# A change to a kernel

A Trainium2 kernel in raw Bass. Each change is traced through the code before it is run; then its result is given, and at the end why.

## The inputs

From the reference program:

~~~python
kernel_name = 'mk_seq_preln_d2_jaxref_r8_08bd29'
~~~

The reference program's inputs, by name, type and shape:

~~~text
L0_attn_x: float32 [4, 512, 128]
L0_attn_w_qkv: float32 [128, 384]
L0_attn_scale: float32 [16, 1, 1]
L0_attn_w_out: float32 [128, 128]
L0_attn_b_out: float32 [128]
L0_ffn_router_w: float32 [128, 16]
L0_ffn_router_b: float32 [16]
L0_ffn_w1: float32 [16, 128, 256]
L0_ffn_b1: float32 [16, 256]
L0_ffn_w2: float32 [16, 256, 128]
L0_ffn_b2: float32 [16, 128]
L1_attn_W_attn: float32 [3072, 128]
L1_attn_b_attn: float32 [3072]
L1_attn_W_proj: float32 [128, 1024]
L1_attn_b_proj: float32 [128]
L1_ffn_w_router: float32 [128, 8]
L1_ffn_w1: float32 [8, 128, 512]
L1_ffn_b1: float32 [8, 512]
L1_ffn_w2: float32 [8, 512, 128]
L1_ffn_b2: float32 [8, 128]
~~~

## The kernel

This version passes the check below. Parts that the changes do not touch are left out, as marked.

~~~python
import math
from contextlib import ExitStack
import numpy as np
import concourse.bass as bass
from concourse import mybir
F32 = mybir.dt.float32
F32R = mybir.dt.float32r
I32 = mybir.dt.int32
BF16 = mybir.dt.bfloat16
U32 = mybir.dt.uint32
ALU = mybir.AluOpType
ACT = mybir.ActivationFunctionType
AX = mybir.AxisListType
P = 128
EPS = 1e-5
MASKED = 1e37
FLOOR = 1e36
TAKEN = -3e38
SENTINEL = 1e37
# ... lines 20 to 27 left out
class Steps:
    def __init__(self, it, per, before=0, per_trip=None):
        self.per, self.n = per, 0
        self.ranked, self.adj = {}, {}
        self.base = it * (per if per_trip is None else per_trip) + before
    def count(self, ins):
# ... lines 34 to 38 left out
def build(nc, a, out):
    B, N, C = a["x"].shape
    NT = N // P
    T = B * NT
    H = 16
    D1 = a["wv1"].shape[1] // H
    TOT = P * NT * (NT + 1) // 2
    OFF = [P * i * (i + 1) // 2 for i in range(NT)]
# ... lines 47 to 50 left out
    with ExitStack() as ctx:
# ... lines 52 to 60 left out
        rneg = sb("rneg", [P, N])
        causal = sb("causal", [P, N])
# ... lines 63 to 102 left out
        with nc.Block() as block:
# ... lines 104 to 110 left out
            def _(act):
                for dst, src in SCALE_LOADS:
                    act.dma_start(dst[:], src).then_inc(scales_loaded, 16)
            @block.gpsimd
            def _(pool):
# ... lines 116 to 120 left out
                last = slice(N - P, N)
# ... lines 122 to 125 left out
                select(strict[:], ALU.is_gt, 0.0, 0, -1, 1)
                select(notdiag[:], ALU.not_equal, 0.0, 0, 1, -1)
                select(rneg[:, last], ALU.is_gt, 0.0, 0, 1, -1)
                select(causal[:, last], ALU.is_ge, -MASKED, 0, 1, -1)
# ... lines 130 to 133 left out
        def attention0():
            UNITS = 4
            PER = H // UNITS
            NU = B * UNITS
            ITEMS = PER * NT
            NS = NU * ITEMS
            LAG = 22
            PV_LAG = LAG + 7
            PR = 12
# ... lines 143 to 145 left out
            def fills_at(s):
# ... lines 147 to 149 left out
                if p == 1 and u == 0 and 2 <= b <= B + 1:
                    out.append(("out", b - 2))
                if p == 1 and u == 2 and 1 <= b <= B:
                    out.append(("y", b - 1))
                if p == 1 and u == 3 and b + 1 < B:
                    out.append(("x", b + 1))
                if p == 3 and 1 <= U <= NU:
                    out.append(("m", U - 1))
                if p == 5 and u == 1 and b < B:
                    out.append(("v", b))
                if p == 7 and U + 1 < NU:
                    out.append(("q", U + 1))
                if p == 11 and U + 1 < NU:
                    out.append(("k", U + 1))
                if p == 15 and 2 <= U < NU + 2:
                    out.append(("o", U - 2))
                return out
            NSTEP = NS + 5 * ITEMS
            FIRST = [("x", 0), ("q", 0), ("k", 0)]
# ... lines 169 to 171 left out
            for use in FIRST + [f for s in range(NSTEP) for f in fills_at(s)]:
                fill_no[use] = len(order)
                order.append(use)
# ... lines 175 to 178 left out
            with ExitStack() as at:
                def sbt(name, shape, dt=F32):
                    return at.enter_context(nc.sbuf_tensor(f"{name}_0", shape, dt))
# ... lines 182 to 187 left out
                rs = sbt("rs", [P, T])
                xn = sbt("xn", [P, NT, C])
                xb = sbt("xb", [P, N])
# ... lines 191 to 195 left out
                high = sbt("high", [P, 2, N], F32R)
                q1 = sbt("q1", [P, 2, N], F32R)
                q2 = sbt("q2", [P, 2, N], F32R)
                kst = sbt("kst", [P, 3, N], F32R)
                top = sbt("top", [P, 2, NT, PER])
                mm = sbt("mm", [P, 2, NT, P])
                pT = sbt("pT", [P, PR, N])
                v_aug = sbt("v_aug", [P, 2, NT, H, VW])
                o_sb = sbt("o_sb", [P, 2, N])
# ... lines 205 to 207 left out
                yt = sbt("yt", [P, N])
# ... lines 209 to 213 left out
                preset = s_("preset")
# ... lines 215 to 241 left out
                def pe_fill(pe, use):
# ... lines 243 to 249 left out
                    elif kind == "q":
                        pe.wait_ge(f_act, act_no["x", n // UNITS])
                        mm_ = pe.matmul(bank[:], wq[:, n % UNITS, :], xb[:], start=True, stop=True)
                    elif kind == "k":
                        pe.wait_ge(f_act, act_no["x", n // UNITS])
                        mm_ = pe.matmul(bank[:], wk[:, n % UNITS, :], xb[:], start=True, stop=True)
                    elif kind == "v":
# ... lines 257 to 260 left out
                    elif kind == "m":
# ... lines 262 to 264 left out
                    elif kind == "o":
# ... lines 266 to 268 left out
                    elif kind == "y":
# ... lines 270 to 278 left out
                def pe_mask(pe, a):
                    U, j = divmod(a, ITEMS)
                    i, g = divmod(j, PER)
                    K = P * (i + 1)
# ... lines 283 to 286 left out
                    pe.matmul(s_bank[a % 4][:, K - P:K], ident_b[:], (pen_rest if i else pen_top)[:], start=True,
                              stop=False, skip_group_check=True)
                def pe_score(pe, a):
                    U, j = divmod(a, ITEMS)
                    i, g = divmod(j, PER)
                    K = P * (i + 1)
                    rows = slice(32 * g, 32 * g + 32)
                    pe.matmul(s_bank[a % 4][:, 0:K], q1[rows, U % 2, i * P:K], kst[rows, U % 3, 0:K], start=False, stop=True,
                              skip_group_check=True).then_inc(scored, 1)
                def pe_shift(pe, c):
                    U, j = divmod(c, ITEMS)
                    kb, g = divmod(j, PER)
                    W = N - P * kb
                    rows = slice(32 * g, 32 * g + 32)
# ... lines 301 to 304 left out
                    pe.matmul(e_bank[c % 2][:, 0:W], kst[rows, U % 3, kb * P:(kb + 1) * P], q2[rows, U % 2, kb * P:N],
                              start=True, stop=True).then_inc(shifted, 1)
                def pe_pv(pe, r):
                    U, kb = divmod(r, NT)
                    b, u = divmod(U, UNITS)
                    pe.wait_ge(cleared, r + 1)
                    if kb == 0:
                        pe.wait_ge(f_act, act_no["v", b])
                        if U >= 1:
                            pe.wait_ge(o_copied, U)
                    for g in range(PER):
                        mm_ = pe.matmul(o_bank[32 * g:32 * g + VW, kb * P:N], v_aug[:, b % 2, kb, PER * u + g, :],
                                        pT[:, (PER * r + g) % PR, 0:N - kb * P], start=(kb == 0), stop=(kb == NT - 1),
                                        skip_group_check=True)
                    mm_.then_inc(pv_done, 1)
                def pe_program(pe):
                    pe.wait_ge(w_loaded[0], 64)
                    pe.wait_ge(preset, PRESETS)
                    for use in FIRST:
                        pe_fill(pe, use)
                    for s0 in range(0, NSTEP, 2):
                        both = (s0, s0 + 1)
                        for s in both:
                            if s < NS:
                                pe_mask(pe, s)
                        for s in both:
                            if s < NS:
                                pe_score(pe, s)
                            if LAG <= s < NS + LAG:
                                pe_shift(pe, s - LAG)
                        for s in both:
                            if s >= PV_LAG and (s - PV_LAG) % NT == 0 and s - PV_LAG < NS:
                                pe_pv(pe, (s - PV_LAG) // NT)
                            for use in fills_at(s):
                                pe_fill(pe, use)
                def dve_stats(dve, c, tiles):
                    t = slice(tiles[0], tiles[-1] + 1)
# ... lines 342 to 348 left out
                def dve_invert_root(dve, c, part, t, done=None):
                    dve.wait_ge(root_ready, part + 1)
                    c.count(dve.reciprocal(rs[:, t], sd[:, t]).then_inc(dve_step, 1))
# ... lines 352 to 354 left out
                def dve_norm(dve):
                    for i in range(NT):
                        ins = dve.tensor_scalar(xn[:, i, :], x_tok[:, i, :], mv[:, i, 0:1], rs[:, i:i + 1],
                                                ALU.subtract, ALU.mult)
                    ins.then_inc(xn_ready, 1)
                def dve_drain(dve, use):
# ... lines 361 to 366 left out
                    if kind == "q":
                        if n >= 2:
                            dve.wait_ge(f_dve, dve_no["m", n - 2])
                        ins = dve.scalar_tensor_tensor(out=q1[:, n % 2, :], in0=bank[:],
                                                       scalar=bq[:, n % UNITS:n % UNITS + 1],
                                                       in1=high[:, 0, :].bitcast(F32), op0=ALU.mult, op1=ALU.add)
                    elif kind == "k":
                        if n >= 3:
                            dve.wait_ge(shifted, ITEMS * (n - 2))
                        ins = dve.scalar_tensor_tensor(out=kst[:, n % 3, :], in0=bank[:], scalar=rowmask[:, 4:5],
                                                       in1=high[:, 1, :].bitcast(F32), op0=ALU.mult, op1=ALU.add)
                    elif kind == "m":
                        if n >= 2:
                            dve.wait_ge(shifted, ITEMS * (n - 1))
                        ins = dve.tensor_tensor(q2[:, n % 2, :], bank[:], q1[:, n % 2, :].bitcast(F32), ALU.add)
                    elif kind == "o":
# ... lines 383 to 391 left out
                        ins = dve.tensor_tensor(dst, o4[:, :, :, 0:D0],
                                                inv[:].unsqueeze(3).to_broadcast([P, NT, PER, D0]), ALU.mult)
                    else:
                        dve.wait_ge(x_biased, n + 1)
                        xs = x_tok[:, n * NT:(n + 1) * NT, :]
                        ins = dve.tensor_tensor(xs, xs, bank[:].rearrange("p (i c) -> p i c", c=C), ALU.add)
                    ins.then_inc(f_dve, 1)
                def dve_max(dve, a):
                    U, j = divmod(a, ITEMS)
                    i, g = divmod(j, PER)
                    K = P * (i + 1)
# ... lines 403 to 405 left out
                    dve.tensor_reduce(top[:, U % 2, i, g:g + 2], psum[:, a % 4:a % 4 + 2, 0:K], AX.X, ALU.max).then_inc(reduced, 1)
                def dve_program(dve):
# ... lines 408 to 410 left out
                    dve_invert_root(dve, c, 0, slice(0, NT))
                    dve_norm(dve)
                    dve_stats(dve, c, range(NT, T))
                    dve_invert_root(dve, c, 1, slice(NT, T), inverted)
                    c.close()
                    dve.wait_ge(scales_ready, 3)
                    dve.wait_ge(preset, PRESETS)
                    for use in FIRST:
# ... lines 419 to 421 left out
                    for s in range(NSTEP + 1):
# ... lines 423 to 425 left out
                        if s < NS and s % 2 == 0:
# ... lines 427 to 430 left out
                def act_drain(act, use):
                    kind, n = use
                    bank = f_bank
                    act.wait_ge(filled, fill_no[use] + 1)
                    if kind == "x":
                        ins = act.activation(xb[:], bank[:], ACT.Copy)
                    elif kind == "q":
                        if n:
                            act.wait_ge(f_dve, dve_no["q", n - 1])
                        ins = act.activation(high[:, 0, :], bank[:], ACT.Identity, bias=zero[:],
                                             scale=sq[:, n % UNITS:n % UNITS + 1])
                    elif kind == "k":
                        if n:
                            act.wait_ge(f_dve, dve_no["k", n - 1])
                        ins = act.activation(high[:, 1, :], bank[:], ACT.Identity, bias=rowmask[:, 3:4],
                                             scale=rowmask[:, 2:3])
                    elif kind == "v":
                        if n >= 2:
                            act.wait_ge(pv_done, (n - 1) * UNITS * NT)
                        ins = act.activation(v_aug[:, n % 2, :, :, 0:D0],
                                             bank[:].rearrange("p (i h d) -> p i h d", h=H, d=D0), ACT.Copy)
                    else:
                        if n:
                            act.wait_ge(filled, fill_no["out", n - 1] + 1)
                        ins = act.activation(yt[:], bank[:], ACT.Copy)
                    ins.then_inc(f_act, 1)
                def act_exp(act, c):
                    j = c % ITEMS
                    W = N - P * (j // PER)
                    act.wait_ge(shifted, c + 2)
                    if c >= PR:
                        act.wait_ge(pv_done, (c - PR) // PER + 1)
                    act.activation(pT[:, c % PR:c % PR + 2, 0:W], psum[:, 4:6, 0:W], ACT.Exp).then_inc(exped, 1)
                def act_out(act, U):
                    act.wait_ge(pv_done, NT * (U + 1))
                    if U >= 2:
                        act.wait_ge(filled, fill_no["o", U - 2] + 1)
                    act.activation(o_sb[:, U % 2, :], o_bank[:], ACT.Copy).then_inc(o_copied, 1)
                def act_program(act):
                    act_root(act, 0, slice(0, NT))
                    act_root(act, 1, slice(NT, T))
                    act.wait_ge(scales_ready, 3)
                    for use in FIRST:
                        if use[0] in BY_ACT:
                            act_drain(act, use)
                    for s in range(NSTEP + 1):
                        for use in fills_at(s - 1) if s else []:
                            if use[0] in BY_ACT:
                                act_drain(act, use)
                        if LAG <= s < NS + LAG and s % 2 == 0:
                            act_exp(act, s - LAG)
                        if s >= PV_LAG and (s - PV_LAG) % ITEMS == ITEMS - PER:
                            U = (s - PV_LAG) // ITEMS
                            if U < NU:
                                act_out(act, U)
# ... lines 486 to 491 left out
                def pool_presets(pool):
                    pool.tensor_copy(ident_b[:], ident[:]).then_inc(preset, 1)
                    pool.memset(mm[:], 0.0).then_inc(preset, 1)
                    pool.memset(pen_rest[:], 0.0).then_inc(preset, 1)
                    pool.wait_ge(preset, 3)
                    pool.affine_select(out=pen_rest[:], in_=pen_rest[:], compare_op=ALU.is_gt, fill=-MASKED, base=0,
                                       pattern=[[-1, P]], channel_multiplier=1).then_inc(preset, 1)
                    pool.wait_ge(preset, 4)
                    pool.tensor_copy(pen_top[:], pen_rest[:]).then_inc(preset, 1)
                    pool.wait_ge(preset, 5)
                    pool.memset(pen_top[0:1, 0:1], 0.0).then_inc(preset, 1)
                    pool.memset(v_aug[:], 0.0).then_inc(preset, 1)
                    pool.wait_ge(preset, 7)
                    pool.memset(v_aug[:, :, :, :, D0:D0 + 1], 1.0).then_inc(preset, 1)
                def pool_clear(pool, r):
                    pool.wait_ge(exped, PER // 2 * (r + 1))
                    slot = PER * r % PR
                    blk = pT[:, slot:slot + PER, 0:P]
                    pool.affine_select(out=blk, in_=blk, compare_op=ALU.is_gt, fill=0.0, base=0,
# ... lines 511 to 515 left out
                def pool_norm(pool, b):
# ... lines 517 to 519 left out
                    for i in range(NT):
                        t = b * NT + i
                        ins = pool.tensor_scalar(xn[:, i, :], x_tok[:, t, :], mv[:, t, 0:1], rs[:, t:t + 1],
                                                 ALU.subtract, ALU.mult)
                    ins.then_inc(xn_ready, 1)
                def pool_rows(pool, U):
# ... lines 526 to 529 left out
                    pool.tensor_copy(rows[:, :, :, 24].bitcast(F32R), top[:, U % 2]).then_inc(m_high, 1)
                    pool.wait_ge(m_high, U + 1)
                    pool.tensor_tensor(rows[:, :, :, 25], top[:, U % 2], rows[:, :, :, 24],
# ... lines 533 to 548 left out
                with nc.Block() as block:
                    @block.sync
                    def _(sp):
                        load_attention(sp, 0)
                        for dst, src in CONST_LOADS:
                            sp.dma_start(dst[:], src).then_inc(const_loaded, 16)
# ... lines 555 to 563 left out
                    @block.gpsimd
                    def _(pool):
                        pool_program(pool)
        def attention1():
            PAIRS = H // 2
            SLOTS1 = NT * PAIRS
            TILES = B * NT
            NS = B * SLOTS1
            KEEP = max(1, int(N * 0.2)) - 1
# ... lines 573 to 578 stand in the diff
            X_AT = 7
            Q_AT = (8, 10, 11, 13, 15, 17, 19, 21)
            K_AT = (9, 10, 12, 14, 16, 18, 20, 22)
# ... lines 582 to 588 stand in the diff
            BY_DVE = ("v", "rs", "dec", "out")
            def fills_at(n):
                b, l = divmod(n, SLOTS1)
                out = []
                if n >= OUT_AFTER and (n - OUT_AFTER) % PAIRS == 0 and (n - OUT_AFTER) // PAIRS < TILES:
# ... lines 594 to 600 stand in the diff
                        out.append(("x", b + 1, 0))
                    if l in Q_AT:
                        out.append(("q", b + 1, Q_AT.index(l)))
                    if l in K_AT:
                        out.append(("k", b + 1, K_AT.index(l)))
                    if l in RS_AT:
                        out.append(("rs", b + 1, RS_AT.index(l)))
                    if l in DEC_AT:
                        out.append(("dec", b + 1, DEC_AT.index(l)))
# ... lines 610 to 623 stand in the diff
                fill_no[use] = len(order)
                order.append(use)
                count = dve_no if use[0] in BY_DVE else act_no
                count[use] = len(count) + 1
            with ExitStack() as at:
                def sbt(name, shape, dt=F32):
                    return at.enter_context(nc.sbuf_tensor(f"{name}_1", shape, dt))
                def s_(name):
                    return at.enter_context(nc.semaphore(f"{name}_1"))
# ... lines 633 to 636 left out
                rs = sbt("rs", [P, T])
                xn = sbt("xn", [P, NT, C])
                xb = sbt("xb", [P, N])
                q_sb = sbt("q_sb", [P, 2, PAIRS, N])
                k_sb = sbt("k_sb", [P, 2, PAIRS, N])
                v_sb = sbt("v_sb", [P, 2, NT, H * D1])
                probs = sbt("probs", [P, PR, N])
                rowmin = sbt("rowmin", [P, PR])
                rsum = sbt("rsum", [P, PR])
                rinv = sbt("rinv", [P, PR])
                pt = sbt("pt", [P, 4, N])
# ... lines 648 to 655 stand in the diff
                o_bank = banks[4:6]
                f_bank = banks[6:8]
                dve_step = s_("dve_step")
                preset = s_("preset")
                var_ready = s_("var_ready")
                root_ready = s_("root_ready")
                xn_ready = s_("xn_ready")
                x_biased = s_("x_biased")
                filled = s_("filled")
# ... lines 665 to 667 left out
                ranked = s_("ranked")
# ... lines 669 to 675 left out
                turned = s_("turned")
# ... lines 677 to 679 left out
                def place(n):
                    b, l = divmod(n, SLOTS1)
                    i, p = divmod(l, PAIRS)
# ... lines 683 to 693 left out
                def pe_fill(pe, use):
# ... lines 695 to 701 left out
                    elif kind == "q":
                        pe.wait_ge(f_act, act_no["x", b, 0])
                        mm = pe.matmul(bank[:], wq[:, j, :], xb[:], start=True, stop=True)
                    elif kind == "k":
                        pe.wait_ge(f_act, act_no["x", b, 0])
                        mm = pe.matmul(bank[:], wk[:, j, :], xb[:], start=True, stop=True)
                    elif kind == "v":
# ... lines 709 to 712 left out
                    elif kind == "rs":
                        K = P * (j + 1)
                        pe.wait_ge(f_act, act_no["k", b, 0])
                        mm = pe.matmul(bank[:, 0:K], q_sb[0:64, b % 2, 0, j * P:K], k_sb[0:64, b % 2, 0, 0:K],
                                       start=True, stop=True)
                    elif kind == "dec":
                        pe.wait_ge(rl_ready, b * NT + j + 1)
                        o = OFF[j]
# ... lines 721 to 725 left out
                        for r in range(j):
                            mm = pe.matmul(bank[:, 0:P * (r + 1)], ones[:], rl[:, OFF[r]:OFF[r] + P * (r + 1)],
                                           start=False, stop=(r == j - 1), skip_group_check=True)
                    else:
                        t = b
                        pe.wait_ge(o_copied, 2 * t + 2)
                        for ch in range(PAIRS):
                            mm = pe.matmul(bank[:, 0:P], yt[:, t % 2, ch, :], wo[:, ch, :],
                                           start=(ch == 0), stop=(ch == PAIRS - 1))
                    mm.then_inc(filled, 1)
                def pe_score(pe, n):
                    b, i, p = place(n)
                    K = P * (i + 1)
# ... lines 739 to 741 left out
                    for h in range(2):
                        rows = slice(64 * h, 64 * h + 64)
                        pe.matmul(s_bank[h][:, 0:K], q_sb[rows, b % 2, p, i * P:K], k_sb[rows, b % 2, p, 0:K],
                                  start=True, stop=True).then_inc(scored, 1)
                def pe_turn(pe, n):
                    _, i, _ = place(n)
                    for h in range(2):
                        pe.wait_ge(normed, 2 * n + h + 1)
                        if n:
                            pe.wait_ge(pt_ready, 2 * (n - 1) + h + 1)
                        for kb in range(i + 1):
                            mm = pe.transpose(t_bank[h][:, kb * P:(kb + 1) * P],
                                              probs[:, (2 * n + h) % PR, kb * P:(kb + 1) * P], ident[:])
                        mm.then_inc(turned, 1)
                def pe_pv(pe, n):
                    b, i, p = place(n)
                    pe.wait_ge(pt_ready, 2 * n + 2)
                    if p == 0:
                        pe.wait_ge(f_dve, dve_no["v", b, 2 * i + 1])
                    if n % 4 == 0 and n >= 8:
                        pe.wait_ge(o_copied, n // 4 - 1)
                    bank = o_bank[n // 4 % 2]
                    cols = slice(p % 4 * P, p % 4 * P + P)
                    for kb in range(i + 1):
                        for h in range(2):
                            c = (2 * p + h) * D1
                            mm = pe.matmul(bank[64 * h:64 * h + 64, cols], v_sb[:, b % 2, kb, c:c + D1],
                                           pt[:, (2 * n + h) % 4, kb * P:(kb + 1) * P],
                                           start=(kb == 0), stop=(kb == i), skip_group_check=True)
                    mm.then_inc(pv_done, 1)
                def pe_program(pe):
                    pe.wait_ge(w_loaded[1], 64)
                    for use in FIRST:
                        pe_fill(pe, use)
# ... lines 776 to 785 stand in the diff
                    t = slice(tiles[0], tiles[-1] + 1)
                    for i in tiles:
                        c.count(dve.bn_stats(st[:, i, :], x_tok[:, i, :]).then_inc(dve_step, 1))
                    dve.wait_ge(dve_step, c.done())
                    for i in tiles:
                        c.count(dve.bn_aggr(mv[:, i, :], st[:, i, :]).then_inc(dve_step, 1))
                    dve.wait_ge(dve_step, c.done())
                    dve.tensor_scalar(ve[:, t], mv[:, t, 1], EPS, None, ALU.add).then_inc(var_ready, 1)
                def dve_invert_root(dve, c, part, t):
                    dve.wait_ge(root_ready, part + 1)
                    c.count(dve.reciprocal(rs[:, t], sd[:, t]).then_inc(dve_step, 1))
                    dve.wait_ge(dve_step, c.done())
                def dve_norm(dve, b):
                    if b:
                        dve.wait_ge(filled, fill_no["x", b - 1, 0] + 1)
                    for i in range(NT):
                        t = b * NT + i
                        ins = dve.tensor_scalar(xn[:, i, :], x_tok[:, t, :], mv[:, t, 0:1], rs[:, t:t + 1],
                                                ALU.subtract, ALU.mult)
                    ins.then_inc(xn_ready, 1)
                def dve_drain(dve, use):
# ... lines 807 to 809 left out
                    if kind == "v":
                        kb, half = divmod(j, 2)
                        cols = slice(half * 512, (half + 1) * 512)
                        ins = dve.tensor_tensor(v_sb[:, b % 2, kb, cols], bank[:], bv1[:, cols], ALU.add)
                    elif kind == "rs":
                        K = P * (j + 1)
                        ins = dve.scalar_tensor_tensor(out=rl[:, OFF[j]:OFF[j] + K], in0=bank[:, 0:K], scalar=0.0,
                                                       in1=rneg[:, N - K:N], op0=ALU.min, op1=ALU.mult)
                    elif kind == "dec":
# ... lines 819 to 825 stand in the diff
                        dve.wait_ge(x_biased, t // NT + 1)
                        ins = dve.tensor_tensor(x_tok[:, t, :], x_tok[:, t, :], bank[:, 0:P], ALU.add)
                    ins.then_inc(f_dve, 1)
                PER_TILE = 2 * ROUNDS
                RANKED_BY = [0] * NSTEP
                k = (TILES - 1) * PER_TILE
                for n in range(NS - 1, -1, -1):
                    RANKED_BY[n] = k
                    room = RANK_ROOM[n // PAIRS % NT] * (1.3 if n < SLOTS1 - PAIRS else 1.0)
                    while k and n <= (1 + (k - 1) // PER_TILE) * PAIRS - 1 - RANK_EARLY and room > 0:
                        k -= 1
                        room -= RANK_COST[(1 + k // PER_TILE) % NT]
# ... lines 838 to 844 stand in the diff
                        if b:
                            dve.wait_ge(adj_ready, (b - 1) * NT + i + 1)
# ... lines 847 to 864 stand in the diff
                def dve_invert(dve, n):
                    k = 2 * n % PR
                    dve.wait_ge(exped, 2 * n + 2)
# ... lines 868 to 875 stand in the diff
                    dve_invert_root(dve, c, 0, slice(0, NT))
                    dve_norm(dve, 0)
                    dve_stats(dve, c, range(NT, T))
                    dve_invert_root(dve, c, 1, slice(NT, T))
                    c.close()
                    for use in FIRST:
                        if use[0] in BY_DVE:
                            dve_drain(dve, use)
                            if use == ("dec", 0, 0):
# ... lines 885 to 887 left out
                    for n in range(NSTEP + 1):
# ... lines 889 to 891 left out
                        if n < NS:
                            dve_bias(dve, n, 0)
                        if 1 <= n <= NS:
                            dve_invert(dve, n - 1)
                        if n < NS:
# ... lines 897 to 899 left out
                        if n < NS:
# ... lines 901 to 906 left out
                def act_drain(act, use):
                    kind, b, j = use
                    bank = fill_bank(use)
                    act.wait_ge(filled, fill_no[use] + 1)
                    if kind == "x":
                        ins = act.activation(xb[:], bank[:], ACT.Copy)
                    elif kind == "q":
                        ins = act.activation(q_sb[:, b % 2, j, :], bank[:], ACT.Identity, bias=bqs[:, j:j + 1], scale=SCALE)
                    else:
                        ins = act.activation(k_sb[:, b % 2, j, :], bank[:], ACT.Identity, bias=bqk_in[:, 1, j:j + 1])
                    ins.then_inc(f_act, 1)
                def act_exp(act, n, h):
                    _, i, _ = place(n)
                    K = P * (i + 1)
                    k = (2 * n + h) % PR
                    act.wait_ge(biased, 2 * n + h + 1)
                    act.activation(probs[:, k, 0:K], probs[:, k, 0:K], ACT.Exp, bias=rowmin[:, k:k + 1], scale=-1.0,
                                   accum_out=rsum[:, k:k + 1]).then_inc(exped, 1)
                def act_copy(act, n, h):
                    _, i, _ = place(n)
                    K = P * (i + 1)
                    act.wait_ge(turned, 2 * n + h + 1)
                    if n >= 2:
                        act.wait_ge(pv_done, n - 1)
                    act.activation(pt[:, (2 * n + h) % 4, 0:K], t_bank[h][:, 0:K], ACT.Copy).then_inc(pt_ready, 1)
                def act_out(act, g):
                    t, half = divmod(g, 2)
                    act.wait_ge(pv_done, 4 * g + 4)
                    if t >= 2:
                        act.wait_ge(f_dve, dve_no["out", t - 2, 0])
# ... lines 937 to 955 stand in the diff
                def pool_clear(pool, b, i):
                    pool.wait_ge(f_dve, dve_no["rs", b, i])
                    pool.memset(rl[:, OFF[i]:OFF[i] + 1], 0.0).then_inc(rl_ready, 1)
# ... lines 959 to 974 stand in the diff
                    K = P * (i + 1)
                    pool.wait_ge(inverted, n + 1)
                    for h in range(2):
                        k = (2 * n + h) % PR
                        pool.tensor_scalar(probs[:, k, 0:K], probs[:, k, 0:K], rinv[:, k:k + 1], None,
                                           ALU.mult).then_inc(normed, 1)
                def pool_bias_x(pool, b):
                    pool.wait_ge(xn_ready, b + 1)
                    xs = x_tok[:, b * NT:(b + 1) * NT, :]
                    pool.tensor_tensor(xs, xs, bo1[:].unsqueeze(1).to_broadcast([P, NT, C]), ALU.add).then_inc(x_biased, 1)
                def pool_program(pool):
# ... lines 986 to 989 left out
                    for n in range(NS):
# ... lines 991 to 997 left out
                        if n % PAIRS == PAIRS - 1 - RANK_EARLY and n // PAIRS + 1 < TILES:
                            pool_penalty(pool, n // PAIRS + 1)
# ... lines 1000 to 1012 left out
        def experts0():
            E, I, TOPK = E0, I0, 4
            rw, b1t, b2t, func = rw0, b1t0, b2t0, ACT.Gelu
            NF = I // P
            HB = 4
# ... lines 1018 to 1023 left out
            with ExitStack() as at:
                def sbt(name, shape, dt=F32):
                    return at.enter_context(nc.sbuf_tensor(f"m0_{name}", shape, dt))
# ... lines 1027 to 1032 left out
                rs = sbt("rs", [P, T])
# ... lines 1034 to 1041 left out
                top = sbt("top", [P, T, 8])
# ... lines 1043 to 1082 left out
                def pe_first(pe, e, u, k):
# ... lines 1084 to 1087 left out
                    cols = slice(k * 512, (k + 1) * 512)
                    for f in range(NF):
# ... lines 1090 to 1092 left out
                        rows = slice(f * P, (f + 1) * P)
                        pe.matmul(bank[:], w1_hi[:, u, rows], xt_hi[:, cols], start=True, stop=False)
                        pe.matmul(bank[:], w1_lo[:, u, rows], xt_hi[:, cols], start=False, stop=False)
                        pe.matmul(bank[:], w1_hi[:, u, rows], xt_lo[:, cols], start=False, stop=True).then_inc(hidden, 1)
# ... lines 1097 to 1106 left out
                def pe_back(pe, e, k):
# ... lines 1108 to 1110 left out
                    for i in range(TC):
                        cols = slice(i * P, (i + 1) * P)
                        mm = pe.transpose(back_bank[k % 2][:, cols], y[:, k % 2, cols], ident[:])
# ... lines 1114 to 1169 left out
                def dve_acc(dve, e, k):
# ... lines 1171 to 1174 left out
                    for i in range(TC):
                        tile = TC * k + i
                        ins = dve.scalar_tensor_tensor(
# ... lines 1178 to 1180 left out
                    ins.then_inc(acc, 1)
# ... lines 1182 to 1191 left out
                def dve_stats(dve, c, q):
# ... lines 1193 to 1199 left out
                    ts = slice(tiles[0], tiles[-1] + 1)
                    dve.tensor_scalar(ve[:, ts], mv[:, ts, 1], EPS, None, ALU.add).then_inc(var_ready, 1)
                def dve_norm(dve, c, q):
                    tiles = range(q * TC, (q + 1) * TC)
                    ts = slice(tiles[0], tiles[-1] + 1)
                    dve.wait_ge(root_ready, q + 1)
                    c.count(dve.reciprocal(rs[:, ts], sd[:, ts]).then_inc(norm_step, 1))
                    dve.wait_ge(norm_step, c.done())
                    for t in tiles:
                        ins = dve.tensor_scalar(xn[:, t, :], x_tok[:, t, :], mv[:, t, 0:1], rs[:, t:t + 1],
                                                ALU.subtract, ALU.mult)
                    ins.then_inc(xn_ready, 1)
                def dve_split(dve, q):
                    cols = slice(q * 512, (q + 1) * 512)
                    dve.wait_ge(xt_ready, q + 1)
                    dve.tensor_copy(xt_hi[:, cols], xt[:, cols]).then_inc(xt_split, 1)
                    dve.wait_ge(xt_split, 2 * q + 1)
                    dve.tensor_tensor(xt_lo[:, cols], xt[:, cols], xt_hi[:, cols].bitcast(F32),
                                      ALU.subtract).then_inc(xt_split, 1)
                def dve_program(dve):
# ... lines 1220 to 1247 left out
                    for t in range(T):
                        step.count(dve.max(top[:, t, :], pr[:, t, :]).then_inc(router_step, 1))
                    dve.wait_ge(router_step, step.done())
                    for t in range(T):
                        step.count(dve.match_replace(out=pk[:, t, :], in_to_replace=top[:, t, :], in_values=pr[:, t, :],
# ... lines 1253 to 1271 left out
                def act_hidden(act, e, u, k):
                    n = e * CH + k
                    for f in range(NF):
# ... lines 1275 to 1280 left out
                        ins = act.activation(hid[:, k % HB, f, :], bank[:], func, bias=bias)
                        ins.then_inc(hid_full, 1)
# ... lines 1283 to 1289 left out
                def act_out(act, e, k):
                    n = e * CH + k
                    act.wait_ge(expert_out, LEAD + n + 1)
                    act.wait_ge(y_back, LEAD + n - 1)
                    apart(act, passed)
                    act.activation(y[:, k % 2, :], o_bank[k % 2][:], ACT.Identity,
                                   bias=b2t[:, bass.ds(e, 1)]).then_inc(y_ready, 1)
                def act_pair(act, t, last):
                    for u in range(2):
                        e = t * 2 + u
                        for k in range(CH):
                            if k + LOOK < CH or u == 0 or not last:
                                act_hidden(act, *later(e, u, k))
                            act_out(act, e, k)
                def act_program(act):
                    lead(act, (hid_read, y_ready))
                    for q in range(CH + 2):
                        if q < CH:
                            ts = slice(q * TC, (q + 1) * TC)
# ... lines 1309 to 1365 left out
        def experts1():
            E, I, NF = E1, I1, I1 // P
# ... lines 1368 to 1375 left out
            W = 2 * C + 2
# ... lines 1377 to 1379 left out
            LEADT = 8
            out_rows = out.rearrange("b n c -> (b n) c")
            with ExitStack() as at:
                def sbt(name, shape, dt=F32):
                    return at.enter_context(nc.sbuf_tensor(f"s_{name}", shape, dt))
# ... lines 1385 to 1390 left out
                rs = sbt("rs", [P, T])
                pay = sbt("pay", [P, T, W])
# ... lines 1393 to 1398 left out
                top = sbt("top", [P, T, 8])
# ... lines 1400 to 1416 left out
                xg = sbt("xg", [P, NBLK, G, W])
# ... lines 1418 to 1445 left out
                turned = s_("turned")
# ... lines 1447 to 1454 left out
                def pe_first(pe, b):
# ... lines 1456 to 1459 left out
                    for f in range(NF):
                        cols = slice(f * P, (f + 1) * P)
                        half = slice(f % 2 * BLK, (f % 2 + 1) * BLK)
                        mm = pe.matmul(h_bank[2 * (b % 2) + f // 2][:, half], wb[:, b % WD, cols], x_t[:, b % 2, :],
# ... lines 1464 to 1466 left out
                def pe_turn(pe, b):
                    pe.wait_ge(fetched[b], 16)
                    if b:
                        pe.wait_ge(x_ready, b)
                    for g in range(G):
                        mm = pe.transpose(turn_bank[:, g * P:(g + 1) * P], xg[:, b, g, C:2 * C], ident[:])
                    mm.then_inc(turned, 1)
                def pe_second(pe, b):
# ... lines 1475 to 1478 left out
                    for f in range(NF):
                        pe.wait_ge(hid_ready, b * NF + f + 1)
                        cols = slice(I + f * P, I + (f + 1) * P)
                        mm = pe.matmul(dst, wb[:, b % WD, cols], hid[:, u, f, :], start=(f == 0), stop=(f == NF - 1))
                    mm.then_inc(expert_out, 1)
                def pe_back(pe, b):
# ... lines 1485 to 1487 left out
                    for g in range(G):
                        cols = slice(g * P, (g + 1) * P)
                        mm = pe.transpose(back_bank[:, cols], y[:, b % 2, cols], ident[:])
                    mm.then_inc(y_back, 1)
                def pe_program(pe):
# ... lines 1493 to 1512 left out
                    pe_turn(pe, 0)
                    for b in range(NBLK + 2):
                        if b < NBLK:
                            pe_first(pe, b)
                        if b + 1 < NBLK:
                            pe_turn(pe, b + 1)
# ... lines 1519 to 1522 left out
                def dve_stats(dve, c, q):
# ... lines 1524 to 1530 left out
                    ts = slice(tiles[0], tiles[-1] + 1)
                    dve.tensor_scalar(ve[:, ts], mv[:, ts, 1], EPS, None, ALU.add).then_inc(var_ready, 1)
                def dve_norm(dve, c, q):
                    tiles = range(q * TC, (q + 1) * TC)
                    ts = slice(tiles[0], tiles[-1] + 1)
                    dve.wait_ge(root_ready, q + 1)
                    c.count(dve.reciprocal(rs[:, ts], sd[:, ts]).then_inc(norm_step, 1))
                    dve.wait_ge(norm_step, c.done())
                    for t in tiles:
                        ins = dve.tensor_scalar(pay[:, t, C:2 * C], x_tok[:, t, :], mv[:, t, 0:1], rs[:, t:t + 1],
                                                ALU.subtract, ALU.mult)
                    ins.then_inc(xn_ready, 1)
                def dve_route(dve):
# ... lines 1544 to 1561 left out
                    for t in range(T):
                        R.count(dve.max(top[:, t, :], pr[:, t, :]).then_inc(router_step, 1))
                    dve.wait_ge(router_step, R.done())
                    for t in range(T):
                        R.count(dve.match_replace(out=pk[:, t, :], in_to_replace=top[:, t, :], in_values=pr[:, t, :],
# ... lines 1567 to 1576 left out
                def dve_places(dve):
# ... lines 1578 to 1582 left out
                    rows = slice(LEADT, LEADT + T)
# ... lines 1584 to 1587 left out
                    src, dst = ca, cb
                    for k in (1, 2, 4, 8):
                        D.count(dve.tensor_tensor(dst[:, rows, :], src[:, rows, :], src[:, LEADT - k:LEADT + T - k, :],
                                                  ALU.add).then_inc(router_step, 1))
                        dve.wait_ge(router_step, D.done())
                        src, dst = dst, src
                    count = src[:, LEADT + T - 1, :]
                    D.count(dve.tensor_tensor(full[:], count.unsqueeze(2).to_broadcast([P, E, LEVELS]),
                                              steps_of[:].unsqueeze(1).to_broadcast([P, E, LEVELS]),
                                              ALU.is_gt).then_inc(router_step, 1))
                    D.count(dve.tensor_tensor(pos[:], within, src[:, LEADT - 1:LEADT + T - 1, :],
                                              ALU.add).then_inc(router_step, 1))
                    dve.wait_ge(router_step, D.done())
                    cols = slice(LEADT, LEADT + E)
                    D.count(dve.tensor_reduce(ea[:, cols], full[:], AX.X, ALU.add).then_inc(router_step, 1))
                    dve.wait_ge(router_step, D.done())
                    one, two = ea, eb
                    for k in (1, 2, 4):
                        D.count(dve.tensor_tensor(two[:, cols], one[:, cols], one[:, LEADT - k:LEADT + E - k],
# ... lines 1607 to 1619 left out
                    D.count(dve.tensor_tensor(before_b[:], one[:, cols].unsqueeze(1).to_broadcast([P, NBLK, E]),
# ... lines 1621 to 1627 left out
                def dve_turned(dve, b):
                    dve.wait_ge(turned, b + 1)
# ... lines 1630 to 1632 left out
                def dve_sum(dve, b):
# ... lines 1634 to 1636 left out
                    for g in range(G):
                        ins = dve.scalar_tensor_tensor(
# ... lines 1639 to 1641 left out
                    ins.then_inc(summed, 1)
# ... lines 1643 to 1658 left out
                def act_hidden(act, b):
# ... lines 1660 to 1662 left out
                    for f in range(NF):
                        half = slice(f % 2 * BLK, (f % 2 + 1) * BLK)
# ... lines 1665 to 1667 left out
                def act_out(act, b):
                    act.wait_ge(expert_out, b + 1)
                    if b >= 2:
                        act.wait_ge(y_back, b - 1)
                    act.activation(y[:, b % 2, :], o_bank[b % 2][:, 0:BLK], ACT.Identity,
                                   bias=wb[:, b % WD, ROW - 1:ROW]).then_inc(y_ready, 1)
# ... lines 1674 to 1761 left out
def kernel(**inputs):
# ... lines 1763 to 1766 left out
    C = x.shape[-1]
    H = i["L0_attn_scale"].shape[0]
# ... lines 1769 to 1812 left out
~~~

## The check

Each version is built for the chip and then run in the instruction-level simulator with its race detector on. The run must end, and the outputs must be finite and agree with the reference within bounds. A version can fail by a data race, a semaphore race, a deadlock, NaN or inf, wrong values, a read of memory that it has not written, or a refusal by the build. The simulator fills memory that was never written with NaN and refuses most reads of bytes that still belong to an earlier tile.

## Change 1, to the kernel above

~~~diff
--- before.py
+++ after.py
@@ -573,6 +573,9 @@
             PAD = -KEEP % 8
             ROUNDS = (KEEP + PAD) // 8
             PR = 10
+            TURN_LAG = 3
+            PV_LAG = 4
+            WOFF = [OFF[i] + PAD * i for i in range(NT)]
             SCALE = -1.0 / math.sqrt(D1)
             wq, wk, wv, wo = attn_weights[1]
             V_LATE = (0, 1, 2, 3, 4, 5)
@@ -582,7 +585,7 @@
             RS_AT = (12, 13, 14, 15)
             DEC_AT = (18, 19, 20, 26)
             V_EARLY = (30, 31)
-            OUT_AFTER = 12
+            OUT_AFTER = 13
             RANK_EARLY = 2
             RANK_COST = (0.33, 0.46, 0.6, 0.73)
             RANK_ROOM = (1.1, 1.45, 1.95, 2.6)
@@ -594,7 +597,14 @@
                     out.append(("out", (n - OUT_AFTER) // PAIRS, 0))
                 if b >= B:
                     return out
-                if l in V_LATE:
+                if b == 0:
+                    if l < 4:
+                        out += [("q", 0, 4 + l), ("k", 0, 4 + l)]
+                    if l < 2:
+                        out.append(("dec", 0, 2 + l))
+                    if 4 <= l < 10:
+                        out.append(("v", 0, l - 2))
+                elif l in V_LATE:
                     out.append(("v", b, 2 + V_LATE.index(l)))
                 if b + 1 < B:
                     if l == X_AT:
@@ -610,14 +620,10 @@
                     if l in V_EARLY:
                         out.append(("v", b + 1, V_EARLY.index(l)))
                 return out
-            FIRST = [("x", 0, 0), ("q", 0, 0), ("k", 0, 0)]
-            for i in range(NT):
-                FIRST += [("rs", 0, i)]
-            for i in range(NT):
-                FIRST += [("dec", 0, i), ("q", 0, i + 1), ("k", 0, i + 1)]
-            for p in range(NT + 1, PAIRS):
+            FIRST = [("x", 0, 0), ("q", 0, 0), ("k", 0, 0)] + [("rs", 0, i) for i in range(NT)] + [("dec", 0, 0)]
+            for p in range(1, 4):
                 FIRST += [("q", 0, p), ("k", 0, p)]
-            FIRST += [("v", 0, 0), ("v", 0, 1)]
+            FIRST += [("dec", 0, 1), ("v", 0, 0), ("v", 0, 1)]
             NSTEP = NS + OUT_AFTER
             fill_no, act_no, dve_no, order = {}, {}, {}, []
             for use in FIRST + [u for n in range(NSTEP) for u in fills_at(n)]:
@@ -648,8 +654,8 @@
                 yt = sbt("yt", [P, 2, PAIRS, P])
                 adj = sbt("adj", [P, TOT])
                 rl = sbt("relu", [P, TOT])
-                w0 = sbt("w0", [P, NT, N + 8])
-                w1 = sbt("w1", [P, NT, N + 8])
+                w0 = sbt("w0", [P, TOT + PAD * NT])
+                w1 = sbt("w1", [P, TOT + PAD * NT])
                 top = sbt("top", [P, NT, 8])
                 s_bank = banks[0:2]
                 t_bank = banks[2:4]
@@ -776,10 +782,10 @@
                     for n in range(NSTEP):
                         if n < NS:
                             pe_score(pe, n)
-                        if 2 <= n < NS + 2:
-                            pe_turn(pe, n - 2)
-                        if 3 <= n < NS + 3:
-                            pe_pv(pe, n - 3)
+                        if TURN_LAG <= n < NS + TURN_LAG:
+                            pe_turn(pe, n - TURN_LAG)
+                        if PV_LAG <= n < NS + PV_LAG:
+                            pe_pv(pe, n - PV_LAG)
                         for use in fills_at(n):
                             pe_fill(pe, use)
                 def dve_stats(dve, c, tiles):
@@ -819,7 +825,7 @@
                         K = P * (j + 1)
                         if b:
                             dve.wait_ge(adj_ready, (b - 1) * NT + j + 1)
-                        ins = dve.scalar_tensor_tensor(out=w0[:, j, 0:K], in0=bank[:, 0:K], scalar=-1.0,
+                        ins = dve.scalar_tensor_tensor(out=w0[:, WOFF[j]:WOFF[j] + K], in0=bank[:, 0:K], scalar=-1.0,
                                                        in1=causal[:, N - K:N], op0=ALU.mult, op1=ALU.add)
                     else:
                         t = b
@@ -838,7 +844,7 @@
                 def dve_rank(dve, t, k):
                     b, i = divmod(t, NT)
                     r, take = divmod(k, 2)
-                    W = P * (i + 1) + PAD
+                    cols = slice(WOFF[i], WOFF[i] + P * (i + 1) + PAD)
                     src = w0 if r == 0 else w1
                     if k == 0:
                         dve.wait_ge(f_dve, dve_no["dec", b, i])
@@ -847,18 +853,18 @@
                     else:
                         dve.wait_ge(ranked, t * PER_TILE + k)
                     if take:
-                        dve.match_replace(out=w1[:, i, 0:W], in_to_replace=top[:, i, :], in_values=src[:, i, 0:W],
+                        dve.match_replace(out=w1[:, cols], in_to_replace=top[:, i, :], in_values=src[:, cols],
                                           imm_value=TAKEN).then_inc(ranked, 1)
                     else:
-                        dve.max(top[:, i, :], src[:, i, 0:W]).then_inc(ranked, 1)
+                        dve.max(top[:, i, :], src[:, cols]).then_inc(ranked, 1)
                 def dve_bias(dve, n, h):
                     b, i, p = place(n)
                     K = P * (i + 1)
                     k = (2 * n + h) % PR
                     if p == 0 and h == 0:
                         dve.wait_ge(adj_ready, n // PAIRS + 1)
-                    if n >= 4:
-                        dve.wait_ge(turned, 2 * (n - 4) + h + 1)
+                    if 2 * n >= PR:
+                        dve.wait_ge(turned, 2 * n - PR + h + 1)
                     dve.wait_ge(scored, 2 * n + h + 1)
                     dve.tensor_tensor_reduce(probs[:, k, 0:K], s_bank[h][:, 0:K], adj[:, OFF[i]:OFF[i] + K], 1.0,
                                              FLOOR, ALU.add, ALU.min, rowmin[:, k:k + 1]).then_inc(biased, 1)
@@ -868,8 +874,8 @@
                     dve.reciprocal(rinv[:, k:k + 2], rsum[:, k:k + 2]).then_inc(inverted, 1)
                 def dve_program(dve):
                     for i in range(NT):
-                        K = P * (i + 1)
-                        dve.memset(w0[:, i, K:K + PAD], SENTINEL).then_inc(preset, 1)
+                        K = WOFF[i] + P * (i + 1)
+                        dve.memset(w0[:, K:K + PAD], SENTINEL).then_inc(preset, 1)
                     dve.wait_ge(preset, NT)
                     c = Steps(0, 2 * T + 2)
                     dve_stats(dve, c, range(NT))
@@ -937,19 +943,21 @@
                     act.activation(yt[:, t % 2, 4 * half:4 * half + 4, :], o_bank[g % 2][:], ACT.Copy).then_inc(o_copied, 1)
                 def act_program(act):
                     act_root(act, 0, slice(0, NT))
+                    act_drain(act, FIRST[0])
                     act_root(act, 1, slice(NT, T))
-                    for use in FIRST:
+                    for use in FIRST[1:]:
                         if use[0] not in BY_DVE:
                             act_drain(act, use)
                     for n in range(NSTEP + 1):
                         for use in fills_at(n - 1) if n else []:
                             if use[0] not in BY_DVE:
                                 act_drain(act, use)
-                        if 2 <= n < NS + 2:
+                        if TURN_LAG <= n < NS + TURN_LAG:
                             for h in range(2):
-                                act_copy(act, n - 2, h)
-                        if n >= 7 and (n - 7) % 4 == 0 and (n - 7) // 4 < NS // 4:
-                            act_out(act, (n - 7) // 4)
+                                act_copy(act, n - TURN_LAG, h)
+                        m = n - PV_LAG - 4
+                        if m >= 0 and m % 4 == 0 and m // 4 < NS // 4:
+                            act_out(act, m // 4)
                         if n < NS:
                             for h in range(2):
                                 act_exp(act, n, h)
@@ -959,16 +967,17 @@
                 def pool_penalty(pool, t):
                     b, i = divmod(t, NT)
                     K = P * (i + 1)
+                    cols = slice(WOFF[i], WOFF[i] + K)
                     pool.wait_ge(ranked, (t + 1) * PER_TILE)
-                    pool.tensor_scalar(w1[:, i, 0:K], w1[:, i, 0:K], TAKEN / 2, MASKED, ALU.is_gt,
+                    pool.tensor_scalar(w1[:, cols], w1[:, cols], TAKEN / 2, MASKED, ALU.is_gt,
                                        ALU.mult).then_inc(pen_step, 1)
                     pool.wait_ge(pen_step, 2 * t + 1)
-                    blk = w1[:, i, P * i:P * (i + 1)]
+                    blk = w1[:, WOFF[i] + P * i:WOFF[i] + K]
                     pool.tensor_tensor(blk, blk, notdiag[:], ALU.mult).then_inc(pen_step, 1)
                     pool.wait_ge(pen_step, 2 * t + 2)
                     if b:
                         pool.wait_ge(biased, 2 * ((b - 1) * SLOTS1 + (i + 1) * PAIRS))
-                    pool.tensor_tensor(adj[:, OFF[i]:OFF[i] + K], w1[:, i, 0:K], w0[:, i, 0:K],
+                    pool.tensor_tensor(adj[:, OFF[i]:OFF[i] + K], w1[:, cols], w0[:, cols],
                                        ALU.subtract).then_inc(adj_ready, 1)
                 def pool_norm(pool, n):
                     _, i, _ = place(n)
~~~

### Trace

1. Hunks, in order.
- 573: adds `TURN_LAG = 3`, `PV_LAG = 4`, `WOFF`.
- 582: `OUT_AFTER` 12 to 13; moves the "out" fills and `NSTEP`.
- 594: batch 0 gets q/k pairs 4 to 7 at l = 0..3, dec 2 and 3 at l = 0, 1, v 2..7 at l = 4..9.
- 610: `FIRST` is shortened and reordered; `fill_no`, `act_no`, `dve_no` and the `f_bank` alternation follow.
- 648: `w0`, `w1` become flat, `[P, TOT + PAD * NT]`.
- 776: `pe_turn` and `pe_pv` run one step later; `t_bank`, `o_bank`, `turned`, `pv_done`.
- 819, 838, 868, 959: `w0`/`w1` addressed through `WOFF`.
- 847: the `turned` wait before the write of `probs` changes.
- 937: ScalarE drains "x" between the two roots; `act_copy` and `act_out` move one step later.

2. Sizes. `RS_AT` and `RANK_COST` have four entries, so NT = 4, N = 512, PAIRS = 8, SLOTS1 = 32. KEEP = 102 − 1 = 101, PAD = 3, ROUNDS = 13. OFF = [0, 128, 384, 768], TOT = 1280.

3. Flat layout: do the tiles overlap or overrun? WOFF = [0, 131, 390, 777]. Tile i spans `P * (i + 1) + PAD`: [0,131), [131,390), [390,777), [777,1292). The size is 1280 + 12 = 1292, an exact fit. The sentinel memsets cover [128,131), [387,390), [774,777), [1289,1292); the "dec" drain writes the K columns in front of each. `match_replace` writes the whole `cols` of `w1` before round 1 reads it. All `w0` and `w1` operands are fp32 in SBUF, and the Trainium skill, SBUF — State Buffer, requires an operand to start at a multiple of its element size, which an element offset satisfies. Space shrinks from 2080 to 1292 floats per tensor.

4. `probs` slot reuse. `dve_bias(n, h)` writes slot `(2 * n + h) % 10`; the previous user is item 2n + h − 10, pair n − 5. Its last reader is `pe_turn(n − 5)`, whose increment for half h brings `turned` to 2(n − 5) + h + 1 = `2 * n - PR + h + 1`. At n = 5, h = 0 the wait is 1; at n = 20, h = 1 it is 32, the second half of turn 15. For n < 5 the slots are fresh. `rowmin` and `rsum` are read by `act_exp` and `dve_invert`, `rinv` by `pool_norm`; all precede that turn through `exped`, `inverted` and `normed`. TensorE issues turn n − 5 at step n − 2, before `pe_score(n)`, so the wait can be met. The bound is exact.

5. `act_copy` against TensorE. At step n ScalarE runs copy m = n − 3 and waits `turned` ≥ 2m + h + 1, issued by TensorE at step n, and `pv_done` ≥ m − 1, meaning pv m − 2, issued at step n − 1. `pe_turn(m)` waits `pt_ready` from copy m − 1 (ScalarE step n − 1). `pe_pv(n − 4)` waits `pt_ready` ≥ 2(n − 4) + 2, the same ScalarE step. `normed` for m comes from `act_exp(m)` three steps back. Every dependency points to the same or an earlier step in producer order.

6. `act_out` and the "out" fill. Group g runs at n = 4g + 8 and waits `pv_done` ≥ 4g + 4: pv 4g + 3, TensorE step 4g + 7. "out" t is filled at step 13 + 8t and waits `o_copied` ≥ 2t + 2: g = 2t + 1, ScalarE step 8t + 12. For t = 0 that is step 12 before 13. `pe_pv(n)` with n % 4 == 0 waits for group n/4 − 2, at ScalarE step n, while TensorE is at step n + 4. For t ≥ 2, `act_out` at step 8t + 8 waits for the drain of "out" t − 2, filled at 8t − 3. Last trips: NSTEP = NS + 13; "out" TILES − 1 falls at NS + 5, the last `act_out` at NS + 4, the last pv at NS + 3, all inside the loops.

7. Completeness of batch 0's fills. q/k: 0..3 in `FIRST`, 4..7 at l = 0..3. dec: 0, 1 in `FIRST`, 2, 3 at l = 0, 1. v: 0, 1, then 2..7. Each appears once, so no dictionary lookup misses.

8. Is k of pair p drained before `pe_score` reads it? Pair 4 is filled at step 0 and drained at ScalarE step 1; score 4 comes at step 4, and pair 7 is filled at step 3 for score 7. Lines 739 to 741, the waits of `pe_score`, are left out. The printed lines give a second order: ScalarE step p − 3 drains q/k p, then `act_copy` of step p − 2 raises `pt_ready` for pair p − 5. For p = 5, `pe_pv(0)` at step 4 waits `pt_ready` ≥ 2 before score 5. For p = 4 TensorE's earlier waits are `pe_turn(0)` at step 3 on `normed` (from `act_exp(0)`, ScalarE step 0, ahead of the drain) and the bank-reuse waits of the fills. Fills alternate over the two `f_bank` banks; (k,0,4) is followed by dec 2, q5, k5, dec 3, q6, so its bank is refilled before step 4, which requires its drain to have finished. That wait sits in lines 683 to 693, left out. The order for pair 4 therefore rests on unprinted lines.

9. Late v and dec. `pe_pv` with p == 0 waits for `dve_no["v", b, 2 * i + 1]`: v3 (filled step 5) is needed at step 12, v5 (step 7) at 20, v7 (step 9) at 28. For batch 0, `RANKED_BY` allows tile t's rounds at steps n ≤ 8t − 3, with room 1.43 per step for n < 8. Tile 1 costs 26 × 0.46, about four rounds a step, so steps 5 down to 0 take about 24 and no tile 2 round is scheduled before dec 2 is drained at step 1; the remainder falls before step 0 and needs dec 1, which is in `FIRST`. Tile 2's rounds start at n = 13 going backwards at 0.6 each against 1.885, four a step over 13..8 (24), the last two near step 7. Tile 3 starts at 21 against 2.535, four a step, down to 15. Correction to the estimate for tile 1: it still has steps 5..0, and dec 2 and 3 are drained long before steps 7 and 15. The lines that call `dve_rank` are left out.

10. Step 7 of batch 0 now holds (v,0,5) followed by (x,1,0), which overwrites `xb`; v6 and v7 are filled at l = 8 and 9, after it. In the passing code `V_LATE` ends at l = 5, before `X_AT = 7`. The "v" fill, lines 709 to 712, is left out, but the printed q and k fills project from `xb`, and the only other normalised input, `xn`, is token-major and is overwritten by `dve_norm(b + 1)` before the "x" fill. ScalarE drains (x,1,0) into `xb` at its step 8. Is v6/v7 ordered against that write? At l = 8 v6 is issued before (q,1,0), which waits on `act_no["x", 1, 0]`. The fill two places back from v6 is v5, a VectorE drain, so its bank wait says nothing of ScalarE. The printed `act_drain` waits only on `filled` ≥ `fill_no[x,1] + 1`, which does not cover v6. v6's read of `xb` and ScalarE's write are unordered. v7 at l = 9 follows (q,1,0)'s wait and reads batch 1's `xb`: wrong values for batch 0's tile 3.

11. ScalarE reorder: the "x" drain needs `xn_ready` from the first root only, and `act_root(1)` needs `var_ready` 2, which VectorE raises after the first root, without the "x" drain. No cycle forms.

12. Weighing. Layout and lag changes close. Batch 0's v6 and v7 are filled after batch 1's "x" fill, on every schedule when B > 1. v6's matmul read against ScalarE's write of `xb` comes first and has no printed order; the wrong v7 would show only at the output comparison. The forecast is a data race on `xb`, with wrong values second.

Verdict before the run: it fails with a data race (chance of passing: 10 in 100).

### Result

The version failed with a data race.

~~~text
RaceCondition: Single-core race (core 0)
WRITE(xb_1) without proper synchronization with prior op READ(xb_1) which is PE instruction #2392, but this WRITE is only synchronized with PE instructions through #2385.
Prior Instruction I-6047 :  PE Matmult wait:S[f_act_1]>=1 out=[dt.float32@psum_set+3072:[[4096, 128], [1, 512]]] in=[dt.float32@wv1_set:[[1024, 128], [1, 512]], dt.float32@xb_1_set+384:[[512, 128], [1, 128]]] start_tensor_calc=True stop_tensor_calc=True tile_size=(128, 128) tile_position=(0, 0)  update:S[filled_1]++1
Current Instruction I-11159 : ACT Activation wait:S[filled_1]>=32 out=[dt.float32@xb_1_set:[[512, 128], [1, 512]]] in=[dt.float32@psum_set+3584:[[4096, 128], [1, 512]], 0, 1, 0] func=ActivationFunctionType.Copy  update:S[f_act_1]++1
~~~

## Trying a fix

Step 10 found this fault. ScalarE's activation waits `filled` >= 32: 17 `FIRST` fills, 13 at l = 0..6, then (v,0,5) and (x,1,0). TensorE's #2392 reads `xb` tile 3 with `wv1` half 0: v6, fill 33 or later. Batch 0's v fills must all precede `X_AT`.

~~~diff
--- before.py
+++ after.py
@@ -603,6 +603,6 @@
                     if l < 2:
                         out.append(("dec", 0, 2 + l))
-                    if 4 <= l < 10:
-                        out.append(("v", 0, l - 2))
+                    if 1 <= l < 7:
+                        out.append(("v", 0, l + 1))
                 elif l in V_LATE:
                     out.append(("v", b, 2 + V_LATE.index(l)))
~~~

v 2..7 now fall at l = 1..6, so (x,1,0) is fill 34 and its `filled` wait covers every batch 0 read of `xb`; v7 reads the right batch too. Step 1 issues four fills over two banks, each drained at step 2 without needing a later TensorE step. q, k and dec stay in place, and their banks are reused sooner. The left-out waits of `pe_score` and the later steps, which the failed run did not reach, are the remaining risk. Chance of passing: 88 in 100.

The patched version passed the check.

The pass bears out the count: with v2 to v7 at l = 1..6, the "x" drain's own wait covers them all. This cures the fault and adds no wait. It gives up only the change's placing of v at l = 4..9; steps 1 to 3 carry one fill more. The layout, lag and `probs` hunks passed only together, and the patched version was not run on a chip. Later batches keep `V_LATE`, which ends before `X_AT`.

## Why change 1 failed

The rule is from the code: `act_drain` for "x" waits only on its own fill count, so its write of `xb` is ordered after the fills issued up to that one and after none issued later. In the passing kernel `V_LATE` ends at l = 5, before `X_AT = 7`.

A chip would be harmed: the Trainium skill, Trainium Architecture — The Big Picture, says engines synchronize only through semaphores, and v7, behind (q,1,0)'s wait, reads batch 1's `xb`.

The trace in hindsight. Step 10 decided it; with the lines of the "v" fill left out, it inferred that this fill reads `xb`, which the message confirms. Its second fault, v7 reading batch 1's data, is absent from the patched version.

Step 9's counts hold on recount, apart from the place of tile 1's remainder: the printed loop takes four of tile 1's 26 rounds off at each of steps 5 to 0 and leaves two, and since `RANKED_BY[0]` is 6, whether those two run before step 0 or in it rests on left-out lines; both need only dec 1, which is in `FIRST`. The other counts are tile 2 four a step over 13 to 8 and two at step 7, and tile 3 four a step over 21 to 16 and two at step 15. Steps 8 and 9 rested on left-out lines; the patched version keeps the steps of the q, k and dec fills and moves only the v fills earlier, and its pass settles those steps for the simulator.

To carry over. When fills that read a single-buffered tile such as `xb` are moved to later steps, list them against the step at which the next batch's fill and drain overwrite it: a drain that waits only on its own fill count covers readers issued before that fill, not after.
